# A change to a kernel

A Trainium2 kernel in raw Bass. Each change is traced through the code before it is run; then its result is given, and at the end why.

## The inputs

From the reference program:

~~~python
kernel_name = 'mk_prb_d1_jaxref_r8_f050e0'
~~~

The reference program's inputs, by name, type and shape:

~~~text
L0_attn_x: float32 [2, 1024, 128]
L0_attn_Wq: float32 [128, 128]
L0_attn_Wk: float32 [128, 128]
L0_attn_Wv: float32 [128, 128]
L0_attn_g_scale: float32 []
L0_ffn_g1: float32 [128]
L0_ffn_g2: float32 [128]
L0_ffn_wq: float32 [128, 128]
L0_ffn_wk: float32 [128, 32]
L0_ffn_wv: float32 [128, 32]
L0_ffn_wo: float32 [128, 128]
L0_ffn_gate: float32 [128, 4]
L0_ffn_w1: float32 [4, 128, 384]
L0_ffn_w2: float32 [4, 384, 128]
L0_ffn_w3: float32 [4, 128, 384]
~~~

## The kernel

This version passes the check below. Parts that the changes do not touch are left out, as marked.

~~~python
from contextlib import ExitStack
import concourse.bass as bass
from concourse import mybir
F32 = mybir.dt.float32
F32R = mybir.dt.float32r
ALU = mybir.AluOpType
ACT = mybir.ActivationFunctionType
AX = mybir.AxisListType
P = 128
BATCH, SEQ, DIM = 2, 1024, 128
TILES = BATCH * SEQ // P
SEQ_TILES = SEQ // P
CT = 4
CHUNKS = TILES // CT
CHUNK = CT * P
HEADS, KV_HEADS, HD = 16, 4, 8
GROUP = 4
GROUPS = HEADS // GROUP
ITERS = BATCH * GROUPS
EXPERTS, HIDDEN = 4, 384
HT = HIDDEN // P
QK_HEADS = 2 * HEADS
ROPE_HEADS = HEADS + KV_HEADS
GROUP_ROPE = GROUP + 1
QK_COLS, ROPE_COLS, V_COLS = 2 * DIM, ROPE_HEADS * HD, DIM + KV_HEADS * HD
# ... lines 26 to 29 left out
BANK = 512
HALVES = 2
HALF_COLS = HALVES * HD
PRODUCT_ROWS = 4 * HD
MAX_ROWS = PRODUCT_ROWS + 1
SHIFT_ROW = PRODUCT_ROWS + 1
SCORE_ROWS = 64
HEAD_ROWS = 64
COS_GROUP_COLS = GROUP * HALF_COLS
ROPE_GROUP_COLS = GROUP_ROPE * HALF_COLS
PAIRS = ((0, 1), (2, 3))
ALL = (0, 1, 2, 3)
COS, CAUSAL = 0, 1
ALL_STEPS = [(COS, half, j, pair, half * BANK, BANK) for half in range(2) for j in range(SEQ_TILES) for pair in PAIRS]
COS_STEPS = len(ALL_STEPS)
for _half in range(2):
    for _j in range((_half + 1) * CT):
        _q0 = max(_j * P, _half * BANK)
        _width = (_half + 1) * BANK - _q0
        ALL_STEPS += [(CAUSAL, _half, _j, heads, _q0, _width) for heads in ((ALL,) if _width <= 256 else PAIRS)]
STEPS = len(ALL_STEPS)
UNITS, UNIT_OF_STEP, LAST_STEP = [], [], []
for _n, _step in enumerate(ALL_STEPS):
    if UNITS and UNITS[-1] == _step[:3]:
        LAST_STEP[-1] = _n
    else:
        UNITS.append(_step[:3])
        LAST_STEP.append(_n)
    UNIT_OF_STEP.append(len(UNITS) - 1)
UNITS_AN_ITERATION = len(UNITS)
# ... lines 60 to 66 stand in the diff
    return kind == CAUSAL and half == j // CT
def unit_steps(iters):
    at = []
    for n in range(iters * UNITS_AN_ITERATION):
        it, u = divmod(n, UNITS_AN_ITERATION)
        last = it * STEPS + LAST_STEP[u]
        step = last + (3 if on_diagonal(u) else 2)
# ... lines 74 to 82 stand in the diff
             ((4, 512, 128, True), (6, 512, 384, True)), ((7, 512, 512, True),)]
MAX_JOBS = [(pair, fill) for fill in range(len(MAX_FILLS)) for pair in range(2)]
EARLY = 10
FIRST_JOBS = [("rope", 0, 0), ("rope", 0, 1)]
EARLY_STEPS = (30, 32, 34, 35, 41, 42, 46, 48, 49, 51)
MAX_STEPS = (8, 10, 12, 14, 16, 18, 19, 22)
FIRST_MAX_STEPS = (4, 5, 7, 8, 10, 11, 13, 14, 16, 17, 19, 20, 21, 22, 23, 25, 26, 27)
def jobs_of(it):
    more = it < ITERS - 1
    out = [(37, 0, ("out", it, 1)), (46, 0, ("out", it, 2))]
    if it == 0:
        out += [(step, 0, ("max", 0, n)) for n, step in enumerate(FIRST_MAX_STEPS)]
        out += [(24, 0, ("out", 0, 0)), (29, 0, ("neg_max", 0, 0)), (12, 0, ("rope", 1, 0)), (15, 0, ("rope", 1, 1))]
        out += [(step, 0, ("cos", 1, n)) for n, step in enumerate((28, 30))]
    else:
        out += [(step, 0, ("max", it, EARLY + n)) for n, step in enumerate(MAX_STEPS)]
# ... lines 99 to 105 left out
JOBS = [(-1, 0, job) for job in FIRST_JOBS]
# ... lines 107 to 110 left out
for _n, (_step, _place, _job) in enumerate(JOBS):
# ... lines 112 to 118 left out
    return max(_exps.get(bank, 0) for bank in banks), max(_fills.get(bank, 0) for bank in banks)
def _add_job(n):
    step, place, (kind, it, a) = JOBS[n]
# ... lines 122 to 131 left out
for _n in range(-1, END + 1):
    if 0 <= _n < ITERS * STEPS:
        _step = _n % STEPS
# ... lines 135 to 147 left out
def build(nc, x, wq_cos, wk_cos, wv_cos, g_scale, g1, g2, wq, wk, wv, wo, gate, w1, w2, w3,
          cos_table, sin_table, out):
    ctx = ExitStack()
    with ctx:
        def sb(name, shape, dt=F32):
            return ctx.enter_context(nc.sbuf_tensor(name, shape, dt))
        def sem(name):
            return ctx.enter_context(nc.semaphore(name))
        def rounded(ap):
            return ap.bitcast(F32R)
# ... lines 158 to 166 left out
        ident = sb("ident", [P, P])
        mask_q = sb("mask_q", [P, BANK])
        stat = sb("stat", [P, TILES, 6])
        s_mean, s_diff, s_var = sb("s_mean", [P, TILES]), sb("s_diff", [P, TILES]), sb("s_var", [P, TILES])
        roots = sb("roots", [P, 2, TILES])
        scales = sb("scales", [P, 2, TILES])
        parts_cos = sb("parts_cos", [P, TILES * QK_HEADS * HALF_COLS])
        parts_rope = sb("parts_rope", [P, TILES * ROPE_HEADS * HALF_COLS])
# ... lines 175 to 185 stand in the diff
        neg_piece = sb("neg_piece", [P, GROUP, SEQ_TILES, 2])
        neg_max = sb("neg_max", [P, GROUP, SEQ_TILES])
        neg_max_parts = sb("neg_max_parts", [P, P])
        out_t = sb("out_t", [P, SEQ])
# ... lines 190 to 192 left out
        probs = sb("probs", [P, PROB_SLOTS, GROUP, BANK])
        masked_scores = sb("masked_scores", [P, 2, BANK], mybir.dt.bfloat16)
# ... lines 195 to 206 left out
        rope_a_of_chunk = [part(start, CT * ROPE_COLS) for start in (5120, 6784)]
# ... lines 208 to 212 left out
        f_stage = [part(7168 + 512 * i, CHUNK) for i in range(2)]
        sum_sq = s_mean
        logits = sb("logits", [P, TILES, EXPERTS])
        g_exp, g_rank = sb("g_exp", [P, TILES, EXPERTS]), sb("g_rank", [P, TILES, EXPERTS])
# ... lines 217 to 223 stand in the diff
        def aux(fill):
            return ps[:, FILL_BANK[fill], :]
        def slot(n):
            return ps[:, SLOTS[SLOT[n]][0]:SLOTS[SLOT[n]][0] + 2, :]
# ... lines 228 to 233 left out
        constants_made = sem("constants_made")
        buffers_cleared = sem("buffers_cleared")
        rows_cleared = sem("rows_cleared")
        weights_scaled = sem("weights_scaled")
        cos_shift_steps = sem("cos_shift_steps")
# ... lines 239 to 245 left out
        q_and_k_copied = sem("q_and_k_copied")
# ... lines 247 to 253 left out
        rope_input_ready = sem("rope_input_ready")
        rope_steps = sem("rope_steps")
        first_halves = sem("first_halves")
        cos_halves = sem("cos_halves")
        rope_halves = sem("rope_halves")
        first_parts_in_psum = sem("first_parts_in_psum")
        first_parts_copied = sem("first_parts_copied")
        first_rows_in_psum = sem("first_rows_in_psum")
        first_rows_copied = sem("first_rows_copied")
        other_rows_copied = sem("other_rows_copied")
        choices_made = sem("choices_made")
        scores_ready = sem("scores_ready")
        probs_ready = sem("probs_ready")
# ... lines 267 to 286 left out
        def step_scores(n):
            kind, half, j, heads, q0, width = ALL_STEPS[n % STEPS]
            if len(heads) == 2:
                return slot(n)[:, :, 0:width]
            return slot(n)[:, :, 0:2 * width].rearrange("p i (a n) -> p i a n", a=2)
        def unit_probs(unit):
            return probs[:, unit % PROB_SLOTS, :, :]
        def step_probs(n):
            it, step = divmod(n, STEPS)
            kind, half, j, heads, q0, width = ALL_STEPS[step]
            lo = q0 - half * BANK
            to = unit_probs(it * UNITS_AN_ITERATION + UNIT_OF_STEP[step])
            if len(heads) == 2:
                return to[:, heads[0]:heads[0] + 2, lo:lo + width]
            return to[:, :, lo:lo + width].rearrange("p (a i) n -> p i a n", i=2)
        def halves_of(c):
# ... lines 303 to 315 stand in the diff
        @block.sync
        def _(sp):
            for c in range(CHUNKS):
# ... lines 319 to 321 left out
                sp.dma_start(dst, src).then_inc(x_landed[c], 16)
            sp.dma_start(g1_col[:, :], g1).then_inc(small_landed, 16)
            sp.dma_start(g2_col[:, :], g2).then_inc(small_landed, 16)
            sp.dma_start(g_col[:, :], g_scale).then_inc(small_landed, 16)
            sp.dma_start(cos_t[:, :], cos_table).then_inc(tables_landed, 16)
            sp.dma_start(sin_t[:, :], sin_table).then_inc(tables_landed, 16)
            sp.dma_start(w_o[:, :], wo).then_inc(rest_landed, 16)
            sp.dma_start(w_gate[:, 0:EXPERTS], gate).then_inc(rest_landed, 16)
            def copy_rows(signal, to, row, of, first, rows):
                sp.dma_start(to[row:row + rows, :], of[first:first + rows, :]).then_inc(signal, 16)
            def lay_out_queries(signal, to, of):
                for h in range(GROUP):
                    base, first = (h % 2) * HEAD_ROWS, h * HALF_COLS
                    copy_rows(signal, to[:, h // 2, :], base, of, first, HALF_COLS)
                    copy_rows(signal, to[:, h // 2, :], base + HALF_COLS, of, first, HALF_COLS)
            def lay_out_key(signal, to, base, of, first):
                copy_rows(signal, to, base, of, first, HALF_COLS)
                copy_rows(signal, to, base + HALF_COLS, of, first + HD, HD)
                copy_rows(signal, to, base + HALF_COLS + HD, of, first, HD)
            def lay_out_cos(it):
                sp.wait_ge(aux_read, fills_through("cos", it, 1))
                if it >= 2:
# ... lines 344 to 353 stand in the diff
            def lay_out_rope(it):
                sp.wait_ge(aux_read, fills_through("rope", it, 1))
                if it >= 2:
                    sp.wait_ge(scores_ready, (it - 1) * STEPS)
                if it < 2:
                    sp.wait_ge(rows_cleared, 2 * it + 2)
                for i in range(2):
                    lay_out_key(rope_laid[it % 2], k_causal_t[it % 2], i * HEAD_ROWS, parts_t["rope"], COS_GROUP_COLS)
                lay_out_queries(rope_laid[it % 2], q_causal_t[it % 2], parts_t["rope"])
            lay_out_rope(0)
            for it in range(ITERS):
                if it < ITERS - 1:
                    lay_out_rope(it + 1)
                if it == GROUPS:
                    sp.dma_start(w_1, w1.rearrange("e i h -> i e h")).then_inc(expert_weights_landed, 16)
                    sp.dma_start(w_3, w3.rearrange("e i h -> i e h")).then_inc(expert_weights_landed, 16)
                    sp.dma_start(w_2, w2.rearrange("e (h i) d -> i (e h) d", i=P)).then_inc(expert_weights_landed, 16)
                sp.wait_ge(aux_read, fills_through("neg_max", it, 0))
# ... lines 372 to 377 left out
            for c in range(CHUNKS):
                b, t0 = divmod(c * CT, SEQ_TILES)
                dst = out[b, t0 * P:(t0 + CT) * P, :].rearrange("(t p) d -> p t d", p=P)
                sp.wait_ge(experts_done["outputs_summed"], (c + 1) * EXPERTS + 2)
                sp.dma_start(dst, x_tok[:, c * CHUNK:(c + 1) * CHUNK].rearrange("p (t d) -> p t d", t=CT))\
                  .then_inc(experts_done["stored"], 16)
            sp.wait_ge(experts_done["stored"], 16 * CHUNKS)
        @block.gpsimd
        def _(pool):
            pool.memset(ident[:, :], 0.0).then_inc(constants_made, 1)
            pool.memset(mask_q[:, :], 0.0).then_inc(constants_made, 1)
            pool.wait_ge(constants_made, 2)
            pool.affine_select(out=ident[:, :], in_=ident[:, :], compare_op=ALU.not_equal, fill=1.0,
                               base=0, pattern=[[-1, P]], channel_multiplier=1).then_inc(constants_made, 1)
            diagonal = mask_q[:, BANK - P:BANK]
            pool.affine_select(out=diagonal, in_=diagonal, compare_op=ALU.is_ge, fill=MASKED,
                               base=0, pattern=[[-1, P]], channel_multiplier=1).then_inc(constants_made, 1)
# ... lines 395 to 403 left out
            pool.memset(v_causal_pad[1][:, :, HD:HD + 1], 1.0).then_inc(buffers_cleared, 1)
            pool.wait_ge(buffers_cleared, 9)
            def clear_rows(i):
# ... lines 407 to 425 stand in the diff
                pool.wait_ge(rope_input_ready, c + 1)
                if c:
                    pool.wait_ge(rope_steps, 4 * c)
                if c >= 2:
                    pool.wait_ge(rope_halves, c - 1)
                rope_in, rope_a = rope_in_of_chunk[c % 2], rope_a_of_chunk[c % 2]
                table = slice((c % 2) * CT * HD, (c % 2 + 1) * CT * HD)
                cos_c = cos_t[:, table].rearrange("p (t d) -> p t d", t=CT)
                sin_c = sin_t[:, table].rearrange("p (t d) -> p t d", t=CT)
                r_in = rope_in.rearrange("p (t h d) -> p t h d", t=CT, d=HD)
                r_a = rope_a.rearrange("p (t h d) -> p t h d", t=CT, d=HD)
                r_b = rope_b.rearrange("p (t h d) -> p t h d", t=CT, d=HD)
                half = HD // 2
                pool.tensor_tensor(r_a, r_in, cos_c.unsqueeze(2).to_broadcast([P, CT, ROPE_HEADS, HD]),
                                   ALU.mult).then_inc(rope_steps, 1)
                for to, of in ((0, half), (half, 0)):
                    pool.tensor_tensor(r_b[:, :, :, to:to + half], r_in[:, :, :, of:of + half],
                                       sin_c[:, :, to:to + half].unsqueeze(2)
# ... lines 444 to 454 stand in the diff
                    pool.wait_ge(value_units_done, (it - 1) * UNITS_AN_ITERATION)
                width = KV_HEADS * HD
                for t in range(SEQ_TILES):
                    at = (b * SEQ_TILES + t) * width + g * HD
                    ins = pool.tensor_copy(v_causal_pad[it % 2][:, t, 0:HD], v_causal[:, at:at + HD])
                ins.then_inc(v_causal_padded, 1)
            def pad_cos_values(it):
                b, g = it // GROUPS, it % GROUPS
                if it:
                    pool.wait_ge(value_units_done, (it - 1) * UNITS_AN_ITERATION + COS_UNITS)
                for t in range(SEQ_TILES):
                    at = (b * SEQ_TILES + t) * DIM + g * GROUP * HD
# ... lines 467 to 483 stand in the diff
                    kind, half, j = UNITS[u]
                    if j == 2 and it < ITERS - 1:
                        pad_causal_values(it + 1)
                        pad_cos_values(it + 1)
                    pool.wait_ge(probs_ready, it * STEPS + LAST_STEP[u] + 1)
                    triangle = unit_probs(it * UNITS_AN_ITERATION + u)[:, :, (j % CT) * P:(j % CT + 1) * P]
# ... lines 490 to 494 left out
                pool.tensor_tensor(x_heads, x_heads, att_cos[:, :, :], ALU.add).then_inc(ffn_in_done["cos_added"], 1)
# ... lines 496 to 502 left out
        def _(act):
# ... lines 504 to 511 left out
            act.wait_ge(constants_made, 4)
# ... lines 513 to 515 left out
            def copy_xt(c):
# ... lines 517 to 519 left out
                act.activation(xn_t[c % 2], ps[:, 6 + c % 2, :], ACT.Copy).then_inc(xt_ready, 1)
            def copy_projections(c):
# ... lines 522 to 524 left out
                unit = units_of_chunk[c % 2]
                act.activation(unit.rearrange("p (t n) -> p t n", t=CT), ps[:, 0:CT, 0:QK_COLS], ACT.Copy)\
                   .then_inc(q_and_k_copied, 1)
# ... lines 528 to 530 left out
                act.activation(v_cos[:, c * CHUNK:(c + 1) * CHUNK].rearrange("p (b t n) -> p b t n", b=2, t=2),
                               v_ps[:, :, :, 0:DIM], ACT.Copy).then_inc(v_copied, 1)
                act.wait_ge(q_and_k_copied, c + 1)
                act.wait_ge(norm_squares_ready, c)
                act.activation(squares, unit, ACT.Square).then_inc(squares_ready, 1)
# ... lines 536 to 538 left out
            def write_first_halves(c):
                cos_parts, rope_parts = halves_of(c)
                act.wait_ge(units_normalised, c + 1)
                act.activation(rounded(cos_parts[:, 0]), units_of_chunk[c % 2], ACT.Copy).then_inc(first_halves, 1)
                act.wait_ge(rope_steps, 4 * c + 4)
                rope_a = rope_a_of_chunk[c % 2]
                act.activation(rounded(rope_parts[:, 0]), rope_a.rearrange("p (h d) -> p h d", d=HD), ACT.Copy)\
                   .then_inc(first_halves, 1)
# ... lines 547 to 551 left out
                copy_projections(c)
                write_first_halves(c - 1)
                root_norms(c)
            for half in range(2):
# ... lines 556 to 564 stand in the diff
                it = n // STEPS
# ... lines 566 to 573 stand in the diff
                elif n == 2 * len(PAIRS):
                    act.wait_ge(cos_halves, CHUNKS)
                    act.wait_ge(rope_halves, CHUNKS - 1)
# ... lines 577 to 587 stand in the diff
                if c >= 2:
                    act.wait_ge(ffn_in_done["projected"], c - 1)
                act.activation(att_t[c % 2], ps[:, c % 2, :], ACT.Copy).then_inc(ffn_in_done["copied"], 1)
            def square(c):
# ... lines 592 to 596 left out
            act.wait_ge(value_units_done, ITERS * UNITS_AN_ITERATION)
# ... lines 598 to 609 left out
            act.wait_ge(gating_done["products"], CHUNKS)
            act.activation(att_t[0], ps[:, 7, :], ACT.Copy).then_inc(gating_done["logits_copied"], 1)
            act.wait_ge(gating_done["weight_steps"], 2)
            act.activation(g_exp[:, :, :], logits[:, :, :], ACT.Exp).then_inc(gating_done["logit_exps"], 1)
            for c in range(CHUNKS):
                for k in range(EXPERTS * HT):
                    act.wait_ge(experts_done["up_products"], c * (EXPERTS * HT) + (k + 1))
                    act.wait_ge(experts_done["hidden"], c * (EXPERTS * HT) + (k + 1))
                    act.activation(gated[k % 2], ps[:, k % 2, :], ACT.Silu).then_inc(experts_done["silus"], 1)
        @block.vector
        def _(dve):
# ... lines 621 to 632 left out
            dve.tensor_tensor(s_mean[:, :], stat[:, :, 1], stat[:, :, 4], ALU.add).then_inc(dve_steps_stats, 1)
            dve.tensor_tensor(s_diff[:, :], stat[:, :, 1], stat[:, :, 4], ALU.subtract).then_inc(dve_steps_stats, 1)
# ... lines 635 to 639 left out
            dve.tensor_scalar(s_mean[:, :], s_mean[:, :], 0.5, None, ALU.mult).then_inc(dve_steps_stats, 1)
# ... lines 641 to 648 left out
            def write_xn(c):
                for t in range(c * CT, (c + 1) * CT):
                    dve.tensor_scalar(xn[:, t * DIM:(t + 1) * DIM], x_tok[:, t * DIM:(t + 1) * DIM],
                                      s_mean[:, t:t + 1], scales[:, 0, t:t + 1],
                                      ALU.subtract, ALU.mult).then_inc(xn_made, 1)
            def read_projections(c):
                r1 = scales[:, 1, c * CT:(c + 1) * CT]
                dve.wait_ge(q_and_k_copied, c + 1)
# ... lines 657 to 659 left out
                dve.tensor_tensor(rope_in.rearrange("p (t n) -> p t n", t=CT), ps[:, 0:CT, QK_COLS:QK_COLS + ROPE_COLS],
                                  r1.unsqueeze(2).to_broadcast([P, CT, ROPE_COLS]), ALU.mult)\
                   .then_inc(rope_input_ready, 1)
# ... lines 663 to 665 left out
                dve.tensor_tensor(v_causal[:, c * width:(c + 1) * width].rearrange("p (b t n) -> p b t n", b=2, t=2),
                                  v_ps[:, :, :, DIM:V_COLS],
                                  r1.rearrange("p (b t) -> p b t", b=2).unsqueeze(3)
                                  .to_broadcast([P, 2, 2, KV_HEADS * HD]), ALU.mult).then_inc(v_read, 1)
                dve.wait_ge(squares_ready, c + 1)
                dve.tensor_reduce(norms, squares.rearrange("p (h d) -> p h d", d=HD), AX.X, ALU.add)\
                   .then_inc(norm_squares_ready, 1)
            def normalise_units(c):
# ... lines 674 to 676 left out
                inv_q, inv_k = [inv_norms.rearrange("p (g w h) -> p w g h", w=2, h=GROUP)[:, w] for w in range(2)]
                dve.tensor_scalar(inv_q, inv_q, 1.0 / NORM_EPS, g_col[:, :], ALU.min, ALU.mult).then_inc(dve_steps_proj, 1)
                dve.tensor_scalar(inv_k, inv_k, 1.0 / NORM_EPS, None, ALU.min).then_inc(dve_steps_proj, 1)
                dve.wait_ge(dve_steps_proj, 3 * c + 3)
# ... lines 681 to 686 stand in the diff
                dve.tensor_tensor(rounded(cos_parts[:, 1]), units_of_chunk[c % 2], cos_parts[:, 0], ALU.subtract)\
                   .then_inc(cos_halves, 1)
            def empty_max(m, it, head, fill):
                at = 0
# ... lines 691 to 693 left out
                for t, key, keys, diagonal in MAX_FILLS[fill]:
                    to, scores = neg_piece[:, head, t, key // BANK:key // BANK + 1], aux(m)[:, at:at + keys]
                    if diagonal:
                        ins = dve.tensor_tensor_reduce(
                            out=masked_scores[:, head % 2, at:at + keys], in0=scores, in1=mask_q[:, BANK - keys:BANK],
                            scale=-1.0, scalar=BIG, op0=ALU.add, op1=ALU.min, accum_out=to)
                    else:
                        ins = dve.tensor_reduce(to, scores, AX.X, ALU.max, negate=True)
                    at += keys
                ins.then_inc(aux_read, 1)
            def normalise(m, it, which):
                b, g = it // GROUPS, it % GROUPS
                half = which % 2
# ... lines 707 to 718 left out
                dve.tensor_tensor(dst.rearrange("p t (h d) -> p t h d", h=GROUP), o[:, :, :, 0:HD],
                                  recip[:, which % 2, :, :].unsqueeze(3).to_broadcast([P, CT, GROUP, HD]),
                                  ALU.mult).then_inc(aux_read, 1)
            recips = [0]
            def empty_banks(n):
                kind, it, a = JOBS[n][2]
                m = FIRST_FILL[n]
                if kind in ("cos", "rope"):
                    rows = 2 * COS_GROUP_COLS if kind == "cos" else ROPE_GROUP_COLS
# ... lines 728 to 734 stand in the diff
                    dve.tensor_copy(rounded(parts_t[kind][0:rows, a * BANK:(a + 1) * BANK]), aux(m)[0:rows, :])\
                       .then_inc(aux_read, 1)
                elif kind == "neg_max":
                    if it >= 1:
# ... lines 739 to 741 left out
                elif kind == "max":
# ... lines 743 to 749 left out
            def shift_of_maxima(read, it):
# ... lines 751 to 757 left out
                dve.tensor_copy(rounded(halves[:, 0]), neg_max[:, :, :]).then_inc(neg_max_steps, 1)
# ... lines 759 to 761 left out
            def copy_sums(n):
                it, u = divmod(n, UNITS_AN_ITERATION)
                kind, half, j = UNITS[u]
                which = 2 * kind + half
                dve.wait_ge(value_units_done, n + 1)
                if kind == CAUSAL:
                    dve.wait_ge(aux_filled, fills_through("out", it, half))
                elif it:
                    dve.wait_ge(aux_filled, fills_through("out", it - 1, 2 + half))
                dve.tensor_copy(out_t[:, half * BANK:(half + 1) * BANK], acc).then_inc(sums_copied, 1)
# ... lines 772 to 775 left out
            dve.tensor_scalar(q_cols, q_cols, g1_col[:, :], float(HD) ** -0.5, ALU.mult, ALU.mult)\
               .then_inc(weights_scaled, 1)
            dve.tensor_scalar(k_cols, k_cols, g1_col[:, :], None, ALU.mult).then_inc(weights_scaled, 1)
            dve.tensor_scalar(w_v[:, DIM:V_COLS], w_v[:, DIM:V_COLS], g1_col[:, :], None, ALU.mult)\
               .then_inc(weights_scaled, 1)
            for c in range(1, CHUNKS):
                write_xn(c)
            dve.tensor_scalar(neg_abs_g[:, :], g_col[:, :], -1.0, None, ALU.mult).then_inc(cos_shift_steps, 1)
            dve.wait_ge(cos_shift_steps, 1)
            dve.tensor_tensor(neg_abs_g[:, :], neg_abs_g[:, :], g_col[:, :], ALU.min).then_inc(cos_shift_steps, 1)
# ... lines 786 to 810 stand in the diff
                chunk = slice(c * CHUNK, (c + 1) * CHUNK)
                dve.wait_ge(ffn_in_done["projected"], c + 1)
                dve.tensor_tensor(xn[:, chunk], xn[:, chunk], ps[:, 2 + c % 2, :], ALU.add)\
                   .then_inc(ffn_in_done["residual"], 1)
            def sum_squares(c):
                dve.wait_ge(ffn_in_done["squares"], c + 1)
                dve.tensor_reduce(sum_sq[:, c * CT:(c + 1) * CT], f_stage[c % 2].rearrange("p (t d) -> p t d", t=CT),
                                  AX.X, ALU.add).then_inc(ffn_in_done["squares_summed"], 1)
# ... lines 819 to 881 left out
            def add_expert(c, e):
# ... lines 883 to 885 left out
                for t in range(CT):
                    acc_t = x_tok[:, c * CHUNK + t * DIM:c * CHUNK + (t + 1) * DIM]
                    at = (c * CT + t) * EXPERTS + e
# ... lines 889 to 892 left out
            for c in range(CHUNKS):
                for e in range(EXPERTS):
                    for h in range(HT):
# ... lines 896 to 899 left out
                        dve.tensor_tensor(hidden[e % 2][:, h, :], gated[k % 2], ps[:, 2 + k % 2, :], ALU.mult)\
# ... lines 901 to 903 left out
                    if e:
                        add_expert(c, e - 1)
                add_expert(c, EXPERTS - 1)
# ... lines 907 to 912 stand in the diff
                    pe.wait_ge(xt_ready, c - 1)
                for t in range(CT):
                    at = (c * CT + t) * DIM
                    ins = pe.transpose(ps[:, 6 + c % 2, t * P:(t + 1) * P], xn[:, at:at + DIM], ident[:, :])
# ... lines 917 to 922 stand in the diff
                              start=True, stop=True)
                pe.wait_ge(v_read, c)
                for t in range(CT):
# ... lines 926 to 934 stand in the diff
                m = FIRST_FILL[n]
                exps, fills = FILL_READ[m]
                if kind == "max":
                    exps, fills = max(exps, FILL_READ[m + 1][0]), max(fills, FILL_READ[m + 1][1])
                if exps:
                    pe.wait_ge(probs_ready, exps)
                if fills:
                    pe.wait_ge(aux_read, fills)
                if kind == "max":
# ... lines 944 to 946 left out
                    at = 0
                    for t, key, keys, diagonal in MAX_FILLS[fill]:
                        at += keys
                        for i in range(2):
                            rows = slice(i * HEAD_ROWS, i * HEAD_ROWS + MAX_ROWS)
# ... lines 952 to 965 left out
                elif kind == "rope":
                    for t in range(CT):
                        at = (b * SEQ_TILES + a * CT + t) * ROPE_HEADS * HALF_COLS + g * ROPE_GROUP_COLS
                        ins = pe.transpose(aux(m)[0:ROPE_GROUP_COLS, t * P:(t + 1) * P],
                                           parts_rope[:, at:at + ROPE_GROUP_COLS], ident[:, :])
                elif kind == "neg_max":
                    ins = pe.transpose(aux(m)[:, 0:P], neg_max_parts[:, :], ident[:, :])
                else:
                    for t in range(CT):
                        lo = (a % 2 * CT + t) * P
                        ins = pe.transpose(aux(m)[:, t * P:(t + 1) * P], out_t[:, lo:lo + P], ident[:, :])
                ins.then_inc(aux_filled, 1)
            def score_step(n):
                it = n // STEPS
                kind, half, j, heads, q0, width = ALL_STEPS[n % STEPS]
                if n % STEPS == 0:
# ... lines 982 to 990 stand in the diff
                if exps:
                    pe.wait_ge(probs_ready, exps)
                if fills:
                    pe.wait_ge(aux_read, fills)
                for h in heads:
# ... lines 996 to 1002 stand in the diff
                    at = a * width if len(heads) == GROUP else 0
                    ins = pe.matmul(slot(n)[:, i, at:at + width], rounded(keys[:, j * P:(j + 1) * P]),
                                    rounded(queries[:, q0:q0 + width]), start=True, stop=True, skip_group_check=True)
                ins.then_inc(scores_ready, 1)
            def value_unit(n):
                it, u = divmod(n, UNITS_AN_ITERATION)
                kind, half, j = UNITS[u]
                pe.wait_ge(probs_ready, it * STEPS + LAST_STEP[u] + 1)
                if j == 0:
                    if n:
                        pe.wait_ge(sums_copied, it * 4 + 2 * kind + half)
                    if half == 0:
                        pe.wait_ge(v_causal_padded if kind == CAUSAL else v_cos_padded, it + 1)
                if on_diagonal(u):
                    pe.wait_ge(masked_zeroed, it * MASKS + j + 1)
                lo = (j % CT) * P if on_diagonal(u) else 0
                for h in range(GROUP):
                    v = v_causal_pad[it % 2][:, j, :] if kind == CAUSAL else v_cos_pad[:, j, h, :]
                    ins = pe.matmul(acc[32 * h:32 * h + 32, lo:], v, unit_probs(n)[:, h, lo:],
                                    start=j == 0, stop=True, skip_group_check=True)
                ins.then_inc(value_units_done, 1)
            warm_up(EARLY_WARM_UP, 5)
# ... lines 1025 to 1031 left out
            pe.wait_ge(rope_halves, 2)
            for n in range(len(FIRST_JOBS)):
                fill_banks(n)
            pe.wait_ge(cos_halves, 2)
            for half in range(2):
                pe.wait_ge(aux_read, half + 1)
# ... lines 1038 to 1053 stand in the diff
                if n < ITERS * STEPS:
# ... lines 1055 to 1062 stand in the diff
                if c >= 2:
                    pe.wait_ge(ffn_in_done["copied"], c - 1)
                for t in range(CT):
                    ins = pe.transpose(ps[:, c % 2, t * P:(t + 1) * P], att_causal[:, c * CT + t, :], ident[:, :])
                ins.then_inc(ffn_in_done["transposed"], 1)
            def project_out(c):
# ... lines 1069 to 1071 left out
                for t in range(CT):
                    ins = pe.matmul(ps[:, 2 + c % 2, t * DIM:(t + 1) * DIM], att_t[c % 2][:, t * P:(t + 1) * P],
# ... lines 1074 to 1077 left out
            pe.wait_ge(probs_ready, ITERS * STEPS)
# ... lines 1079 to 1094 left out
            def gate(c):
                pe.wait_ge(gating_done["copied"], c + 1)
                pe.matmul(ps[32 * c:32 * c + 32, 7, :], w_gate[:, :], xf_t[:, c * CHUNK:(c + 1) * CHUNK],
                          start=True, stop=True, skip_group_check=True).then_inc(gating_done["products"], 1)
# ... lines 1099 to 1161 left out
~~~

## The check

Each version is built for the chip and then run in the instruction-level simulator with its race detector on. The run must end, and the outputs must be finite and agree with the reference within bounds. A version can fail by a data race, a semaphore race, a deadlock, NaN or inf, wrong values, a read of memory that it has not written, or a refusal by the build. The simulator fills memory that was never written with NaN and refuses most reads of bytes that still belong to an earlier tile. The race detector takes semaphore waits and drains, with what follows from them, as order. Queue order serves between TensorE's matmuls and transposes, except in the row-tile case below; on another engine it does not order a compute instruction's write after an earlier compute instruction's read, whatever the distance. It also counts as data races, when nothing orders them, two engines on one PSUM bank and 32-partition quadrant, reads included; two matmuls from different row tiles of one tiling mode into one bank and quadrant; and two Pool instructions in which different Q7 cores both read or both write the same 16 partitions, the cores being counted from each operand's start partition. A wait on an engine's compute instruction covers its earlier compute instructions. Most reads of SBUF or PSUM bytes last written under another tensor's name are refused, padding included.

## Change 1, to the kernel above

~~~diff
--- before.py
+++ after.py
@@ -60,7 +60,7 @@
 COS_UNITS = sum(u[0] == COS for u in UNITS)
 MASKS = SEQ_TILES
 PROB_SLOTS = 4
-EARLY_WARM_UP, WARM_UP = 28, 4
+EARLY_WARM_UP, BETWEEN_CHUNKS, WARM_UP = 28, 6, 6
 LAST_OF_HALF = [n for n, u in enumerate(UNITS) if n + 1 == len(UNITS) or UNITS[n + 1][:2] != u[:2]]
 def on_diagonal(unit):
     kind, half, j = UNITS[unit]
@@ -74,9 +74,14 @@
         if n:
             step = max(step, at[-1] + (3 if UNITS[u][2] == 0 else 1))
         at.append(step)
+    for n, (kind, half, j) in enumerate(UNITS * iters):
+        if kind == CAUSAL and j == half * CT + 2:
+            at[n] = at[n + 1]
     return at
 UNIT_STEP = unit_steps(ITERS)
-UNITS_AT = {step: n for n, step in enumerate(UNIT_STEP)}
+UNITS_AT = {}
+for _n, _step in enumerate(UNIT_STEP):
+    UNITS_AT.setdefault(_step, []).append(_n)
 END = UNIT_STEP[-1] + 1
 MAX_FILLS = [((4, 0, 512, False),), ((5, 0, 512, False),), ((6, 0, 512, False),), ((7, 0, 512, False),),
              ((0, 0, 128, True), (2, 0, 384, True)), ((1, 0, 256, True), (5, 512, 256, True)), ((3, 0, 512, True),),
@@ -175,11 +180,12 @@
         v_cos = sb("v_cos", [P, TILES * DIM])
         v_causal = sb("v_causal", [P, TILES * KV_HEADS * HD])
         q_cos_t = [sb(f"q_cos_t{i}", [P, 2, SEQ]) for i in range(2)]
-        k_cos_t = [sb(f"k_cos_t{i}", [P, SEQ]) for i in range(2)]
+        k_cos_t = [sb(f"k_cos_t{i}", [P, 2, SEQ]) for i in range(2)]
         q_causal_t = [sb(f"q_causal_t{i}", [P, 2, SEQ]) for i in range(2)]
         k_causal_t = [sb(f"k_causal_t{i}", [P, SEQ]) for i in range(2)]
         parts_t = {n: sb(f"parts_t_{n}", [P, SEQ]) for n in ("cos", "rope")}
-        choose_q, choose_k = sb("choose_q", [P, 2, P]), sb("choose_k", [P, P])
+        choose = sb("choose", [P, 4, P])
+        rest_of_q, rest_of_k = sb("rest_of_q", [P, 1]), sb("rest_of_k", [P, 1])
         neg_max_t = sb("neg_max_t", [2 * GROUP * SEQ_TILES, P])
         v_cos_pad = sb("v_cos_pad", [P, SEQ_TILES, GROUP, 32])
         v_causal_pad = [sb(f"v_causal_pad{i}", [P, SEQ_TILES, 32]) for i in range(2)]
@@ -217,7 +223,7 @@
         g_cmp = sb("g_cmp", [P, 6, TILES])
         comb = sb("comb", [P, TILES * EXPERTS])
         neg_abs_g = sb("neg_abs_g", [P, 1])
-        cos_shift = sb("cos_shift", [P, 1])
+        cos_shift, shift_parts, shift_rows = sb("cos_shift", [P, 1]), sb("shift_parts", [P, 2]), sb("shift_rows", [P, 2])
         unused = sb("unused", [P, 3])
         ps = ctx.enter_context(nc.psum_tensor("ps", [P, 8, BANK], F32))
         acc = ps[:, 4, :]
@@ -303,13 +309,11 @@
             width_cos, width_rope = CT * QK_HEADS * HALF_COLS, CT * ROPE_HEADS * HALF_COLS
             return [flat[:, c * width:(c + 1) * width].rearrange("p (h s d) -> p s h d", s=HALVES, d=HD)
                     for flat, width in ((parts_cos, width_cos), (parts_rope, width_rope))]
-        def cos_row(h):
-            return (h % 2 * 2 + h // 2) * PRODUCT_ROWS
         def cos_parts_of(it, a, t):
             at = ((it // GROUPS * SEQ_TILES + a * CT + t) * GROUPS + it % GROUPS) * 2 * COS_GROUP_COLS
             return parts_cos[:, at:at + 2 * COS_GROUP_COLS]
         def first_rows(i, half):
-            to = (q_cos_t[0][:, 0, :], q_cos_t[0][:, 1, :], k_cos_t[0])[i]
+            to = (q_cos_t, k_cos_t)[i // 2][0][:, i % 2, :]
             return rounded(to[:, half * BANK:(half + 1) * BANK])
         def rope_columns(c):
             return w_qk[:, QK_COLS:].rearrange("p (g c) -> p g c", g=GROUPS)[:, :, c]
@@ -344,10 +348,11 @@
                     sp.wait_ge(scores_ready, (it - 2) * STEPS + COS_STEPS)
                 signal = cos_laid[it % 2]
                 if it == 1:
-                    sp.wait_ge(rows_cleared, 5)
+                    sp.wait_ge(rows_cleared, 6)
                 for h in range(GROUP):
-                    first = cos_row(h)
-                    lay_out_key(signal, k_cos_t[it % 2], first, parts_t["cos"], COS_GROUP_COLS + h * HALF_COLS)
+                    first = h % 2 * HEAD_ROWS
+                    lay_out_key(signal, k_cos_t[it % 2][:, h // 2, :], first, parts_t["cos"],
+                                COS_GROUP_COLS + h * HALF_COLS)
                     for i in range(2):
                         copy_rows(signal, q_cos_t[it % 2][:, h // 2, :], first + i * HALF_COLS, parts_t["cos"],
                                   h * HALF_COLS, HALF_COLS)
@@ -407,19 +412,23 @@
                 pool.memset(q_causal_t[i][:, :, :], 0.0).then_inc(rows_cleared, 1)
                 pool.memset(k_causal_t[i][:, :], 1.0).then_inc(rows_cleared, 1)
             clear_rows(0)
-            pool.memset(choose_q[:, :, :], 0.0).then_inc(choices_made, 1)
+            pool.memset(choose[:, :, :], 0.0).then_inc(choices_made, 1)
+            pool.memset(rest_of_k[:, :], 0.0).then_inc(choices_made, 1)
             pool.wait_ge(constants_made, 4)
-            pool.wait_ge(choices_made, 1)
+            pool.wait_ge(choices_made, 2)
+            for i in range(2):
+                pool.memset(rest_of_k[i * HEAD_ROWS + PRODUCT_ROWS:(i + 1) * HEAD_ROWS, :], 1.0).then_inc(choices_made, 1)
+                pool.wait_ge(choices_made, 3 + i)
             for a in range(2):
                 ones_q = ident[:, 2 * a * HALF_COLS:2 * (a + 1) * HALF_COLS].rearrange("p (i s) -> p i s", i=2)
-                to_q = choose_q[:, a, :].rearrange("p (i a r) -> p i a r", i=2, a=2)[:, :, a, :]
+                to_q = choose[:, a, :].rearrange("p (i r) -> p i r", i=2)
                 for first in (0, HALF_COLS):
                     pool.tensor_copy(rounded(to_q[:, :, first:first + HALF_COLS]), ones_q).then_inc(choices_made, 1)
                 ones_k = ident[:, COS_GROUP_COLS + 2 * a * HALF_COLS:COS_GROUP_COLS + 2 * (a + 1) * HALF_COLS]
                 ones_k = ones_k.rearrange("p (i s) -> p i s", i=2)
-                to_k = choose_k[:, :].rearrange("p (i a r) -> p i a r", i=2, a=2)[:, :, a, :]
+                to_k = choose[:, 2 + a, :].rearrange("p (i r) -> p i r", i=2)
                 for to, of in ((to_k[:, :, 0:HALF_COLS], ones_k), (to_k[:, :, HALF_COLS:HALF_COLS + HD], ones_k[:, :, HD:]),
-                               (to_k[:, :, HALF_COLS + HD:], ones_k[:, :, 0:HD])):
+                               (to_k[:, :, HALF_COLS + HD:PRODUCT_ROWS], ones_k[:, :, 0:HD])):
                     pool.tensor_copy(rounded(to), of).then_inc(choices_made, 1)
             pool.wait_ge(tables_landed, 32)
             def rotate(c):
@@ -444,11 +453,6 @@
                                        .to_broadcast([P, CT, ROPE_HEADS, half]), ALU.mult).then_inc(rope_steps, 1)
                 pool.wait_ge(rope_steps, 4 * c + 3)
                 pool.tensor_tensor(rope_a, rope_a, rope_b, ALU.add).then_inc(rope_steps, 1)
-            def write_second_rope_halves(c):
-                rope_parts, rope_a = halves_of(c)[1], rope_a_of_chunk[c % 2]
-                pool.wait_ge(first_halves, 2 * c + 2)
-                pool.tensor_tensor(rounded(rope_parts[:, 1]), rope_a.rearrange("p (h d) -> p h d", d=HD), rope_parts[:, 0],
-                                   ALU.subtract).then_inc(rope_halves, 1)
             def pad_causal_values(it):
                 b, g = it // GROUPS, it % GROUPS
                 if it >= 2:
@@ -467,17 +471,17 @@
                     one = v_cos[:, at:at + GROUP * HD].rearrange("p (h d) -> p h d", h=GROUP)
                     ins = pool.tensor_copy(v_cos_pad[:, t, :, 0:HD], one)
                 ins.then_inc(v_cos_padded, 1)
-            rotate(0)
-            for c in range(1, CHUNKS):
+            for c in range(CHUNKS):
                 rotate(c)
-                write_second_rope_halves(c - 1)
             pool.wait_ge(v_copied, 2)
             pool.wait_ge(v_read, 2)
             pad_cos_values(0)
-            write_second_rope_halves(CHUNKS - 1)
             pad_causal_values(0)
             clear_rows(1)
-            pool.memset(q_cos_t[1][:, :, :], 0.0).then_inc(rows_cleared, 1)
+            pool.wait_ge(cos_shift_steps, 9)
+            pool.tensor_copy(rounded(q_cos_t[1][:, :, :]), rest_of_q[:, :].unsqueeze(2).to_broadcast([P, 2, SEQ]))\
+                .then_inc(rows_cleared, 1)
+            pool.memset(k_cos_t[1][:, :, :], 1.0).then_inc(rows_cleared, 1)
             for it in range(ITERS):
                 b, g = it // GROUPS, it % GROUPS
                 for u in (u for u in range(UNITS_AN_ITERATION) if on_diagonal(u)):
@@ -556,9 +560,12 @@
                 act.wait_ge(first_parts_in_psum, half + 1)
                 act.activation(rounded(parts_t["cos"][:, half * BANK:(half + 1) * BANK]), ps[:, 6 + half, :], ACT.Copy)\
                    .then_inc(first_parts_copied, 1)
-            for i in range(3):
+            act.wait_ge(cos_shift_steps, 9)
+            act.wait_ge(choices_made, 14)
+            for i in range(4):
                 act.wait_ge(first_rows_in_psum, i + 1)
-                act.activation(first_rows(i, 0), ps[:, 5 + i, :], ACT.Copy).then_inc(first_rows_copied, 1)
+                act.activation(first_rows(i, 0), ps[:, 4 + i, :], ACT.Identity, bias=(rest_of_q, rest_of_k)[i // 2][:, :])\
+                   .then_inc(first_rows_copied, 1)
             load_table(0, ACT.Exp)
             write_first_halves(CHUNKS - 1)
             for n in range(ITERS * STEPS):
@@ -566,8 +573,6 @@
                 number = it * UNITS_AN_ITERATION + UNIT_OF_STEP[n % STEPS]
                 if number >= PROB_SLOTS and (n % STEPS == 0 or UNIT_OF_STEP[n % STEPS - 1] != UNIT_OF_STEP[n % STEPS]):
                     act.wait_ge(value_units_done, number - PROB_SLOTS + 1)
-                if n == 0:
-                    act.wait_ge(cos_shift_steps, 3)
                 if n == len(PAIRS):
                     act.wait_ge(cos_halves, CHUNKS - 1)
                     act.wait_ge(rope_steps, 4 * (CHUNKS - 1))
@@ -577,11 +582,7 @@
                 elif n == 3 * len(PAIRS):
                     act.wait_ge(rope_halves, CHUNKS)
                 act.wait_ge(scores_ready, n + 1)
-                if ALL_STEPS[n % STEPS][0] == COS:
-                    act.activation(step_probs(n), step_scores(n), ACT.Exp, bias=cos_shift[:, :])\
-                       .then_inc(probs_ready, 1)
-                else:
-                    act.activation(step_probs(n), step_scores(n), ACT.Exp).then_inc(probs_ready, 1)
+                act.activation(step_probs(n), step_scores(n), ACT.Exp).then_inc(probs_ready, 1)
             load_table(1, ACT.Sqrt)
             def copy_attention(c):
                 act.wait_ge(ffn_in_done["transposed"], c + 1)
@@ -681,6 +682,11 @@
                 unit_h = units_of_chunk[c % 2].rearrange("p (h d) -> p h d", d=HD)
                 dve.tensor_tensor(unit_h, unit_h, inv_norms.unsqueeze(2).to_broadcast([P, CT * QK_HEADS, HD]),
                                   ALU.mult).then_inc(units_normalised, 1)
+            def write_second_rope_halves(c):
+                rope_parts, rope_a = halves_of(c)[1], rope_a_of_chunk[c % 2]
+                dve.wait_ge(first_halves, 2 * c + 2)
+                dve.tensor_tensor(rounded(rope_parts[:, 1]), rope_a.rearrange("p (h d) -> p h d", d=HD), rope_parts[:, 0],
+                                   ALU.subtract).then_inc(rope_halves, 1)
             def write_second_cos_halves(c):
                 cos_parts = halves_of(c)[0]
                 dve.wait_ge(first_halves, 2 * c + 1)
@@ -728,7 +734,7 @@
                     if kind == "rope" and it >= 1:
                         dve.wait_ge(rope_laid[(it - 1) % 2], ((it - 1) // 2 + 1) * LAID["rope"])
                     if kind == "cos" and it == 1:
-                        dve.wait_ge(first_rows_in_psum, 6)
+                        dve.wait_ge(first_rows_in_psum, 8)
                     elif kind == "cos":
                         dve.wait_ge(cos_laid[(it - 1) % 2], it // 2 * LAID["cos"])
                     dve.wait_ge(aux_filled, m + 1)
@@ -786,25 +792,44 @@
             dve.wait_ge(cos_shift_steps, 2)
             dve.tensor_scalar(cos_shift[:, :], neg_abs_g[:, :], COS_BOUND, 0.0, ALU.add, ALU.min)\
                .then_inc(cos_shift_steps, 1)
+            dve.wait_ge(constants_made, 4)
+            for s in range(HALVES):
+                dve.tensor_tensor(shift_rows[:, s:s + 1], ident[:, SHIFT_ROW + s:SHIFT_ROW + s + 1],
+                                  ident[:, HEAD_ROWS + SHIFT_ROW + s:HEAD_ROWS + SHIFT_ROW + s + 1], ALU.add)\
+                   .then_inc(cos_shift_steps, 1)
+            dve.wait_ge(cos_shift_steps, 5)
+            dve.tensor_copy(rounded(shift_parts[:, 0:1]), cos_shift[:, :]).then_inc(cos_shift_steps, 1)
+            dve.wait_ge(cos_shift_steps, 6)
+            dve.tensor_tensor(rounded(shift_parts[:, 1:2]), cos_shift[:, :], shift_parts[:, 0:1], ALU.subtract)\
+               .then_inc(cos_shift_steps, 1)
+            dve.wait_ge(cos_shift_steps, 7)
+            dve.tensor_tensor(shift_rows[:, :], shift_rows[:, :], shift_parts[:, :], ALU.mult).then_inc(cos_shift_steps, 1)
+            dve.wait_ge(cos_shift_steps, 8)
+            dve.tensor_tensor(rest_of_q[:, :], shift_rows[:, 0:1], shift_rows[:, 1:2], ALU.add).then_inc(cos_shift_steps, 1)
             read_projections(0)
             normalise_units(0)
             for c in range(1, CHUNKS):
                 read_projections(c)
                 write_second_cos_halves(c - 1)
+                write_second_rope_halves(c - 1)
                 normalise_units(c)
                 if c == 2:
                     for n in range(len(FIRST_JOBS)):
                         empty_banks(n)
             write_second_cos_halves(CHUNKS - 1)
-            for i in range(3):
-                dve.wait_ge(first_rows_in_psum, 4 + i)
-                dve.tensor_copy(first_rows(i, 1), ps[:, 5 + i, :]).then_inc(other_rows_copied, 1)
+            write_second_rope_halves(CHUNKS - 1)
+            dve.wait_ge(choices_made, 14)
+            for i in range(4):
+                dve.wait_ge(first_rows_in_psum, 5 + i)
+                dve.tensor_scalar(first_rows(i, 1), ps[:, 4 + i, :], (rest_of_q, rest_of_k)[i // 2][:, :], None, ALU.add)\
+                   .then_inc(other_rows_copied, 1)
             dve.wait_ge(buffers_cleared, 9)
             for n in range(END + 1):
                 for job in JOBS_AT.get((n, 0), []):
                     empty_banks(job)
-                if n in UNITS_AT and UNITS_AT[n] % UNITS_AN_ITERATION in LAST_OF_HALF:
-                    copy_sums(UNITS_AT[n])
+                for unit in UNITS_AT.get(n, []):
+                    if unit % UNITS_AN_ITERATION in LAST_OF_HALF:
+                        copy_sums(unit)
                 for job in JOBS_AT.get((n, 1), []):
                     empty_banks(job)
             def add_attention(c):
@@ -907,6 +932,9 @@
         @block.tensor
         def _(pe):
             pe.wait_ge(constants_made, 4)
+            def warm_up(products, wait_bank):
+                for _ in range(products):
+                    pe.matmul(ps[:, wait_bank, 0:P], ident[:, :], ident[:, :], start=True, stop=True)
             def transpose_xn(c):
                 pe.wait_ge(xn_made, CT * c + CT)
                 if c >= 2:
@@ -917,6 +945,8 @@
                 ins.then_inc(xt_in_psum, 1)
             def project_chunk(c):
                 pe.wait_ge(xt_ready, c + 1)
+                if c:
+                    warm_up(BETWEEN_CHUNKS, 6 + c % 2)
                 pe.wait_ge(rope_input_ready, c)
                 for t in range(CT):
                     pe.matmul(ps[:, t, 0:QK_COLS + ROPE_COLS], xn_t[c % 2][:, t * P:(t + 1) * P], w_qk[:, :],
@@ -926,9 +956,6 @@
                     v_out = ps[:, 4 + t // 2, (t % 2) * V_COLS:(t % 2 + 1) * V_COLS]
                     ins = pe.matmul(v_out, xn_t[c % 2][:, t * P:(t + 1) * P], w_v[:, :], start=True, stop=True)
                 ins.then_inc(projected, 1)
-            def warm_up(products, wait_bank):
-                for _ in range(products):
-                    pe.matmul(ps[:, wait_bank, 0:P], ident[:, :], ident[:, :], start=True, stop=True)
             def fill_banks(n):
                 kind, it, a = JOBS[n][2]
                 b, g = it // GROUPS, it % GROUPS
@@ -982,9 +1009,9 @@
                     if it:
                         pe.wait_ge(cos_laid[it % 2], (it + 1) // 2 * LAID["cos"])
                     else:
-                        pe.wait_ge(first_rows_copied, 3)
-                if n == FIRST_MAX_STEPS[0]:
-                    pe.wait_ge(other_rows_copied, 3)
+                        pe.wait_ge(first_rows_copied, 4)
+                if n == 3:
+                    pe.wait_ge(other_rows_copied, 4)
                 if n % STEPS == COS_STEPS:
                     pe.wait_ge(neg_max_laid, (it + 1) * LAID["neg_max"])
                 exps, fills = STEP_READ[n]
@@ -996,7 +1023,7 @@
                     i, a = h % 2, h // 2
                     if kind == COS:
                         rows = slice(i * HEAD_ROWS, (i + 1) * HEAD_ROWS)
-                        keys, queries = k_cos_t[it % 2][rows, :], q_cos_t[it % 2][rows, a, :]
+                        keys, queries = k_cos_t[it % 2][rows, a, :], q_cos_t[it % 2][rows, a, :]
                     else:
                         rows = slice(i * HEAD_ROWS, i * HEAD_ROWS + SCORE_ROWS)
                         keys, queries = k_causal_t[it % 2][rows, :], q_causal_t[it % 2][rows, a, :]
@@ -1038,16 +1065,19 @@
                 for t in range(CT):
                     ins = pe.transpose(ps[:, 6 + half, t * P:(t + 1) * P], cos_parts_of(0, half, t), ident[:, :])
                 ins.then_inc(first_parts_in_psum, 1)
-            pe.wait_ge(choices_made, 11)
+            pe.wait_ge(choices_made, 14)
             pe.wait_ge(v_read, CHUNKS)
             pe.wait_ge(first_parts_copied, 2)
             for half in range(2):
-                for i, choice in enumerate((choose_q[:, 0, :], choose_q[:, 1, :], choose_k[:, :])):
+                for i in range(4):
                     if half:
                         pe.wait_ge(first_rows_copied, i + 1)
-                    pe.matmul(ps[:, 5 + i, :], rounded(choice), rounded(parts_t["cos"][:, half * BANK:(half + 1) * BANK]),
-                              start=True, stop=True).then_inc(first_rows_in_psum, 1)
-            warm_up(WARM_UP, 4)
+                    pe.matmul(ps[:, 4 + i, :], rounded(choose[:, i, :]),
+                              rounded(parts_t["cos"][:, half * BANK:(half + 1) * BANK]), start=True, stop=True)\
+                      .then_inc(first_rows_in_psum, 1)
+            pe.wait_ge(q_and_k_copied, CHUNKS)
+            pe.wait_ge(rope_input_ready, CHUNKS)
+            warm_up(WARM_UP, 3)
             pe.wait_ge(rope_input_ready, CHUNKS)
             pe.wait_ge(buffers_cleared, 9)
             for n in range(END + 1):
@@ -1055,8 +1085,8 @@
                     score_step(n)
                 for job in JOBS_AT.get((n, 0), []):
                     fill_banks(job)
-                if n in UNITS_AT:
-                    value_unit(UNITS_AT[n])
+                for unit in UNITS_AT.get(n, []):
+                    value_unit(unit)
                 for job in JOBS_AT.get((n, 1), []):
                     fill_banks(job)
             def transpose_attention(c):
~~~

### Trace

1. Hunks in order.
- `BETWEEN_CHUNKS` 6, `WARM_UP` 6.
- `unit_steps`: causal unit j == half*CT+2 moves to the step of the next unit; `UNITS_AT` holds lists.
- `k_cos_t` becomes [P,2,SEQ]; new `choose` [P,4,P], `rest_of_q`, `rest_of_k`, `shift_parts`, `shift_rows`.
- `cos_row` removed; `first_rows` covers four targets.
- SP: `rows_cleared` 6; heads at rows `h % 2 * HEAD_ROWS`.
- Pool: `choose`, `rest_of_k`, `choices_made`; second rope halves removed; fills of `q_cos_t[1]`, `k_cos_t[1]`.
- ACT: four first-row copies from banks 4 to 7 with bias; Exp loses its bias.
- DVE: second rope halves, `cos_shift_steps` to 9, `first_rows_in_psum` 8, banks 4 to 7.
- PE: warm-ups in banks 6, 7 and 3; waits changed; `n == 3`; lists of value units.

2. Counts. `choices_made`: 2 memsets, 2 row memsets, then per `a` 2+3 copies, total 14; ACT, DVE and PE wait for 14. The copies into `choose` follow `pool.wait_ge(choices_made, 2)`, and each row memset is waited for at 3 and 4. `cos_shift_steps`: 3 old, 2 `shift_rows` (5), then 6, 7, 8, 9, each read preceded by its wait. `rows_cleared`: 2+2+1+1 = 6. `first_rows_in_psum`: 8. `LAID["cos"]` is left out; per head there are still 3+2 DMAs. All counts agree.

3. Values of the shift. `choose[:, i, :]` has nonzero columns 0..31 and 64..95, so PSUM rows 32..63 and 96..127 are 0. `rest_of_q` holds the high part at rows 33 and 97, the low part at 34 and 98, zero elsewhere; `rest_of_k` is 1 on rows 32..63 and 96..127. The contraction over 64 rows adds `cos_shift` once. For buffer 1, Pool broadcasts `rest_of_q` and sets keys to 1; SP overwrites rows 0..31 and 64..95 only. Later uses of buffer 0 keep the remaining rows. The shift is reproduced, so removing the Exp bias and its wait is consistent.

4. Operands. The `rest_of_k` memsets start at partitions 32 and 96, with cores counted from the start partition; each is separated from its Pool neighbours by a wait, except the second against nothing later on those bytes. `pool.memset(k_cos_t[1], 1.0)` has the form of `k_causal_t`'s memset. `rest_of_q` as a pointer scalar with a PSUM input is one PSUM tensor input. SBUF grows by about 8.5 KiB; the total cannot be formed.

5. Warm-up between chunks, bank `6 + c % 2`. `xt_ready` c+1 is incremented by `copy_xt(c)`, the reader of that bank, so the write follows the read. The next writer is `transpose_xn(c+2)` on PE. For c=2 and 3 the later users are `fill_banks` and the transposes, also PE. Closed by `pe.wait_ge(xt_ready, c + 1)`.

6. First rows in banks 4 to 7, half 0. Bank 4 and 5 last held `v_ps`, read by ACT (`v_copied`) and DVE (`v_read`). PE waits `v_read` CHUNKS and `first_parts_copied` 2; the latter comes after `copy_projections(3)` on ACT and covers it. Banks 6 and 7 are covered by the same wait. Half 1 waits `first_rows_copied` i+1 per bank. DVE waits 5+i, and so follows ACT's read through PE. No overlap here.

7. Does `acc` (bank 4) get written while DVE copies it? DVE now reads bank 4 at i=0. The first value unit has `LAST_STEP[0]` = 1, so step 1+2 = 3. In trip n=3 `score_step(3)` runs first and waits `other_rows_copied` 4, ahead of `value_unit(0)`. It also precedes `FIRST_MAX_STEPS[0]` = 4. Whether `SLOTS` for steps 0..2 avoid banks 4 to 7 is left out; the passing code ran steps 0..3 before its own such wait. Closed for `acc`.

8. Final warm-up in bank 3. Readers of `ps[:, 0:CT]` are the ACT copy (`q_and_k_copied`) and the DVE product (`rope_input_ready`); both are waited at CHUNKS. Score matmuls follow in PE queue order. The warm-up uses the full array and scores use 64-row tiles, a different tiling mode.

9. Second rope halves on DVE. `write_second_rope_halves(c)` reads `rope_a_of_chunk[c % 2]` after `first_halves` 2c+2, which follows ACT's wait on `rope_steps` 4c+4. Pool's `rotate(c)` for c≥2 waits `rope_halves` c-1 before rewriting `rope_a`. Cycle test, c=1: DVE waits `first_halves` 2; ACT issues `copy_projections(1)`, `write_first_halves(0)` (needs `units_normalised` 1, done, and `rotate(0)`, needing `rope_input_ready` 1). No cycle. At c=2, `rope_halves` reaches 2 before `empty_banks(0)`, which PE's `wait_ge(rope_halves, 2)` needs. `write_second_rope_halves(3)` needs `write_first_halves(3)`, after ACT's first-row copies, which need PE half 0 only; PE score step 0 needs only ACT. It resolves.

10. Waits lost with the Pool block: `pool.wait_ge(first_halves, 2c+2)`. They ordered later Pool writes after ACT's and Pool's reads of `rope_a`, `units`. The later writes include `q_cos_t[1]`, `k_cos_t[1]`, `clear_rows(1)`, the pads. `rope_a_of_chunk` comes from `part(...)`, whose base is left out. The ACT waits at steps 2, 4, 6 (`cos_halves`, `rope_steps`, `rope_halves`) indicate that `part` lies in `probs`, written by ACT, and those waits stay. Pool's first write to a `triangle` of `probs` follows `probs_ready`. `rotate(2)` overwrites `rope_a[0]` after `rope_halves` 1, which follows ACT's read through `first_halves` 2.

11. Moved value units. Steps: cos 0..31; causal half 0: j0 32,33; j1 34,35; j2 36; j3 37; half 1: j0..j3 38..45; j4 46,47; j5 48,49; j6 50; j7 51; STEPS = 52. Unit numbers: causal half 0 is 16..19, half 1 is 20..27. Before the move: unit 16 at 36, 17 at 38, 18 at 39, 19 at 40, 20 at 43. Unit 18 moves to 40, with 19. ACT reuses unit 18's slot at unit 22 (step 42), waiting `value_units_done` 19; PE reaches trip 40 needing exps of at most step 39. No cycle. Half 1: unit 24 at 50, 25 at 52, 26 at 53, 27 at 54; 26 moves to 54 (next step 2). Its slot is reused by next unit 2, step 4. Fine. On the last iteration END is unchanged. Order within the list is ascending, so `value_units_done` counts stay valid, and `copy_sums` units 19 and 27 keep their steps. `pad_cos_values(it+1)` waits for cos units only.

12. DVE `cos` job for it=1 overwrites `parts_t["cos"]` after `first_rows_in_psum` 8, covering all eight reads. The reads of `first_rows(i, 1)` begin at step 8 (keys j=4), after the wait at step 3.

13. Weighing. No printed line gives a fault. The open risks are the hidden `SLOTS` map against banks 4 to 7 in steps 0..2, the hidden base of `part`, and SBUF space. The riskiest new access is DVE's read of bank 4 against `value_unit(0)`'s write, closed by `pe.wait_ge(other_rows_copied, 4)` at n == 3. The forecast is a pass.

Verdict before the run: it passes the check (chance of passing: 66 in 100).

### Result

The version passed the check. It also gave the right result on a Trainium2 chip.

## Why change 1 passed

A near version failed with a data race:

~~~text
RaceCondition: Serialization hazard (Pool instruction with Q7 core 0 writing SBUF partitions 32-47 then Pool instruction with Q7 core 2 writing SBUF partitions 32-47): the earlier instruction is Pool instruction #23 and engine Pool is only synchronized with Pool instructions through #22 when the current instruction issues; two Q7 cores both reading, or both writing, the same 16 SBUF partitions at the same time can corrupt data and hang the Pool engine (seen on trn2 hardware). Make the Pool engine wait for the earlier instruction's completion before it issues the current one.
Earlier instruction:
[cut]
~~~

From that version to this one:

~~~diff
--- before.py
+++ after.py
@@ -419,4 +419,5 @@
             for i in range(2):
                 pool.memset(rest_of_k[i * HEAD_ROWS + PRODUCT_ROWS:(i + 1) * HEAD_ROWS, :], 1.0).then_inc(choices_made, 1)
+                pool.wait_ge(choices_made, 3 + i)
             for a in range(2):
                 ones_q = ident[:, 2 * a * HALF_COLS:2 * (a + 1) * HALF_COLS].rearrange("p (i s) -> p i s", i=2)
~~~

The fragile place is the loop of Pool memsets on `rest_of_k[i * HEAD_ROWS + PRODUCT_ROWS:(i + 1) * HEAD_ROWS, :]`, partitions 32-63 and 96-127. The deciding rule comes from the check and the message: two unordered Pool instructions may not write the same 16 partitions through different Q7 cores, cores being counted from the operand's start partition. It concerns partitions, not bytes.

The first memset starts at 32, so core 0 writes 32-47; it is likely #23. The second memset writes only 96-127, so the later instruction is likely the first `pool.tensor_copy` into `choose`, which starts at partition 0 and has core 2 on 32-47. In the near version the last wait on that count, `pool.wait_ge(choices_made, 2)`, came before both memsets. The line `pool.wait_ge(choices_made, 3 + i)` completes each memset before the next Pool instruction issues; the value 4 does the same for 96-127 against cores 6 and 7. These memsets are new in this change.

The Trainium skill, "GPSIMD Engine Reference", agrees that consecutive Pool instructions are no barrier between cores. On trn2 this has been seen to corrupt data and hang the engine, as the message says; the near version was not run on a chip.

The trace in hindsight. Steps 2 and 4 decided it: step 2 found the row memsets waited for at 3 and 4. Step 4 is false in "except the second against nothing later on those bytes": the second memset is followed by the wait at 4, and that wait matters, since the copies into `choose` write partitions 96-127 through other cores. Step 13 ranked bank 4 as the riskiest access; the near version failed at the memsets. The counts 14, 9, 6, 8, 52 and the unit steps recount correctly. Step 7 rested on left-out `SLOTS` and the passing code, step 10 on a guess about `part`, step 2 on left-out `LAID`. The pass settles those and SBUF space for the check.

To carry over. When a change adds a Pool write that starts at a partition other than 0, count its cores from that start and check for a wait on its completion before the next Pool write that covers those partitions from another start, even into a different tensor.
